# Graph network forward pass: edge convolutions, typed attention and edge MLP

A Trainium2 kernel in raw Bass, and a series of changes to it. Each change is traced through the code, then its result is given.

Node stages walk 56 tiles of 896 nodes in 28 pairs: SP loads half `h`, DVE, PE and ACT compute, and ACT stores, with load and output buffers doubled by `h` while scratch tiles such as `y`, `xc` and `sq` are shared. Edge stages walk 392 tiles of 128 edges; most gather node rows, sum those that share a target with a matmul, and scatter the totals with an accumulating DMA. Engines are ordered only by semaphores. A `Signal` keeps a `base` that `close` advances by the increments of a finished stage, so that the waits of the next stage count on from there. A `Chain` makes DVE wait for its own linked instructions one by one.

## The inputs

The reference program's inputs, by name, type and shape:

~~~text
x: float32 [50000, 64]
src: int32 [50000]
dst: int32 [50000]
edge_attr_32: float32 [50000, 32]
edge_type_2: int32 [50000]
edge_type_9: int32 [50000]
node_type_2: int32 [50000]
L0_gnn_weights: float32 [3, 18, 64, 64]
L0_gnn_biases: float32 [3, 18, 64]
L1_gnn_W1: float32 [64, 128]
L1_gnn_b1: float32 [128]
L1_gnn_g1: float32 [128]
L1_gnn_be1: float32 [128]
L1_gnn_W2: float32 [128, 64]
L1_gnn_b2: float32 [64]
L1_gnn_g2: float32 [64]
L1_gnn_be2: float32 [64]
L1_gnn_W3: float32 [64, 64]
L1_gnn_b3: float32 [64]
L2_gnn_Wk: float32 [2, 64, 64]
L2_gnn_Wq: float32 [2, 64, 64]
L2_gnn_Wv: float32 [2, 64, 64]
L2_gnn_Wa: float32 [2, 64, 64]
L2_gnn_Ratt: float32 [4, 2, 16, 16]
L2_gnn_Rmsg: float32 [4, 2, 16, 16]
L2_gnn_pri: float32 [4, 2]
L2_gnn_skip: float32 [2]
L3_gnn_u: float32 [16, 64]
L3_gnn_W1: float32 [96, 128]
L3_gnn_b1: float32 [128]
L3_gnn_W2: float32 [128, 64]
L3_gnn_b2: float32 [64]
L3_gnn_W3: float32 [192, 64]
L3_gnn_b3: float32 [64]
L3_gnn_W4: float32 [64, 64]
L3_gnn_b4: float32 [64]
~~~

## The kernel

This version passes the check below. Parts that the changes do not touch are left out, as marked.

~~~python
from contextlib import ExitStack
import concourse.bass as bass
from concourse import mybir
ALU = mybir.AluOpType
ACT = mybir.ActivationFunctionType
F32 = mybir.dt.float32
I32 = mybir.dt.int32
AX = mybir.AxisListType.X
P = 128
N = 50000
D = 64
G7 = 7
SN = G7 * P
NJ = -(-N // SN)
NP = NJ * SN
NT = NP // P
ET = NP // P
EP = ET * P
NR = NP + P
R9 = 9
NPAIR = 5
VALID_LAST = N - (NJ - 1) * SN
HEADS, HD = 4, 16
FE = 32
EPS = 1e-5
LEAK = 0.01
LOWEST = -3.0e38
class Signal:
    def __init__(self, nc, ctx, name):
        self.sem = ctx.enter_context(nc.semaphore(name))
        self.base = 0
    def at(self, n):
        return n + self.base if self.base else n
    def close(self, n):
        self.base += n
class Chain:
    def __init__(self, steps):
        self.steps, self.per, self.n, self.loops = steps, 0, 0, 0
    def turn(self, i):
        if isinstance(i, int) and i == 0:
            self.first = True
        else:
            if self.first:
                self.per, self.first = self.n, False
        self.i, self.n = i, 0
    def link(self, eng, ins):
        self.n += 1
        ins.then_inc(self.steps.sem, 1)
        eng.wait_ge(self.steps.sem, self.steps.at(self.i * self.per + self.n))
    def close(self, turns):
        per = self.n if self.first else self.per
        assert self.first or self.n == self.per
        self.steps.close(per * turns)
def turns(eng, count, body):
    body(0)
    if count > 1:
        with eng.Fori(1, count) as i:
            body(i)
class Env:
    pass
def node_view(table, j, width=None):
    return table[bass.ts(j, SN), :].rearrange("(q p) d -> p q d", p=P)
def bc(ap, n=D):
    return ap.unsqueeze(2).to_broadcast([ap.shape[0], ap.shape[1], n])
def layernorm_relu(nc, g, dve, chain, n, x, xc, sq, st, out):
    s = g.ns
    total, mean, ssq, std, rstd = (st[:, k] for k in range(5))
    chain.link(dve, nc.vector.tensor_reduce(total, x, AX, ALU.add))
    chain.link(dve, nc.vector.tensor_scalar(mean, total, 1.0 / D, None, ALU.mult))
    chain.link(dve, nc.vector.tensor_tensor(xc, x, bc(mean), ALU.subtract))
    chain.link(dve, nc.vector.tensor_tensor(sq, xc, xc, ALU.mult))
    nc.vector.tensor_reduce(ssq, sq, AX, ALU.add).then_inc(s.squares.sem, 1)
    dve.wait_ge(s.root.sem, s.root.at(n + 1))
    chain.link(dve, nc.vector.reciprocal(rstd, std))
    chain.link(dve, nc.vector.tensor_tensor(sq, xc, bc(rstd), ALU.mult))
    return nc.vector.tensor_scalar(out, sq, 0.0, None, ALU.max)
def deviation(nc, g, act, n, st):
    s = g.ns
    act.wait_ge(s.squares.sem, s.squares.at(n + 1))
    nc.scalar.activation(st[:, 3], st[:, 2], ACT.Sqrt, scale=1.0 / D, bias=g.eps[:, 0:1]).then_inc(s.root.sem, 1)
def node_programs(nc, g, block, loads, stores, nl, ns):
    s = g.ns
    @block.sync
    def _(sp):
        def pair(i):
            for h in range(2):
                if not isinstance(i, int):
                    sp.wait_ge(s.stored[h].sem, s.stored[h].at(16 * ns * i)).then_inc(g.sp_gate, 1)
                for dst, src in loads(2 * i + h, h):
                    sp.dma_start(dst, src).then_inc(s.loaded[h].sem, 16)
        turns(sp, NJ // 2, pair)
        for h in range(2):
            sp.wait_ge(s.stored[h].sem, s.stored[h].at(16 * ns * (NJ // 2)))
def node_close(s, nl, ns):
    for h in range(2):
        s.loaded[h].close(16 * nl * (NJ // 2))
        s.stored[h].close(16 * ns * (NJ // 2))
def stage_norm(nc, g, name, first, acc_in, relu_only=False):
    s = g.ns
    with ExitStack() as ctx:
        sb = lambda n, sh, d=F32: ctx.enter_context(nc.sbuf_tensor(f"{name}_{n}", sh, d))
# ... lines 102 to 114 left out
        def _(dve):
            def pair(i):
                chain.turn(i)
                for h in range(2):
# ... lines 119 to 123 left out
                    else:
                        cur = inp[h][:, 0]
                        for k in range(1, len(acc_in)):
                            chain.link(dve, nc.vector.tensor_tensor(xc[:], cur, inp[h][:, k], ALU.add))
                            cur = xc[:]
                        last = nc.vector.tensor_scalar(out[h][:], cur, 0.0, None, ALU.max)
                    last.then_inc(s.ready.sem, 1)
                    dve.wait_ge(s.ready.sem, s.ready.at(2 * i + h + 1))
            turns(dve, NJ // 2, pair)
        @block.scalar
        def _(act):
            def pair(i):
                for h in range(2):
                    j = 2 * i + h
                    if first:
                        deviation(nc, g, act, j, st)
                    act.wait_ge(s.ready.sem, s.ready.at(j + 1))
                    act.dma_start(node_view(g.T0, j), out[h][:]).then_inc(s.stored[h].sem, 16)
                    for a in zeroed:
                        act.dma_start(node_view(a, j), g.zeros[:, 0:G7 * D].rearrange("p (q d) -> p q d", q=G7)).then_inc(s.stored[h].sem, 16)
                    if first:
                        act.dma_start(g.acc68[bass.ts(j, SN), :].rearrange("(p q) d -> p (q d)", p=P), g.zeros[:, 0:G7 * (D + HEADS)]).then_inc(s.stored[h].sem, 16)
                        act.dma_start(g.count[bass.ts(j, SN), :].rearrange("(p q) d -> p (q d)", p=P), g.zeros[:, 0:G7]).then_inc(s.stored[h].sem, 16)
                        act.dma_start(g.high[bass.ts(j, SN), :].rearrange("(p q) d -> p (q d)", p=P), g.lowest[:, 0:G7 * HEADS]).then_inc(s.stored[h].sem, 16)
            turns(act, NJ // 2, pair)
# ... lines 149 to 154 left out
def stage_first_residual(nc, g):
    s = g.ns
    name = "n2"
    with ExitStack() as ctx:
        sb = lambda n, sh, d=F32: ctx.enter_context(nc.sbuf_tensor(f"{name}_{n}", sh, d))
# ... lines 160 to 170 left out
        def _(dve):
            def pair(i):
                chain.turn(i)
                for h in range(2):
# ... lines 175 to 178 left out
                    for k in range(1, na):
                        chain.link(dve, nc.vector.tensor_tensor(y[:], cur, inp[h][:, 1 + k], ALU.add))
                        cur = y[:]
                    chain.link(dve, nc.vector.tensor_tensor(x1[h][:], cur, inp[h][:, 0], ALU.add))
                    chain.link(dve, layernorm_relu(nc, g, dve, chain, 2 * i + h, x1[h][:], xc[:], sq[:], st, y[:]))
                    nc.vector.tensor_tensor(out[h][:], y[:], bc(g.dinv[:, bass.ts(2 * i + h, G7)]), ALU.mult).then_inc(s.ready.sem, 1)
                    dve.wait_ge(s.ready.sem, s.ready.at(2 * i + h + 1))
            turns(dve, NJ // 2, pair)
        @block.scalar
        def _(act):
            def pair(i):
                for h in range(2):
                    j = 2 * i + h
                    deviation(nc, g, act, j, st)
                    act.wait_ge(s.ready.sem, s.ready.at(2 * i + h + 1))
                    act.dma_start(node_view(g.X, j), x1[h][:]).then_inc(s.stored[h].sem, 16)
                    act.dma_start(node_view(g.T0, j), out[h][:]).then_inc(s.stored[h].sem, 16)
                    for a in g.acc:
                        act.dma_start(node_view(a, j), g.zeros[:, 0:G7 * D].rearrange("p (q d) -> p q d", q=G7)).then_inc(s.stored[h].sem, 16)
            turns(act, NJ // 2, pair)
# ... lines 199 to 202 left out
def stage_conv_stats(nc, g, name, channels):
    s = g.ns
    HALF = SN // 2
    with ExitStack() as ctx:
        sb = lambda n, sh, d=F32: ctx.enter_context(nc.sbuf_tensor(f"{name}_{n}", sh, d))
        pb = lambda n, sh: ctx.enter_context(nc.psum_tensor(f"{name}_{n}", sh, F32))
# ... lines 209 to 307 left out
def stage_conv_next(nc, g, name, channels, weight):
    s = g.ns
    with ExitStack() as ctx:
        sb = lambda n, sh, d=F32: ctx.enter_context(nc.sbuf_tensor(f"{name}_{n}", sh, d))
        pb = lambda n, sh: ctx.enter_context(nc.psum_tensor(f"{name}_{n}", sh, F32))
# ... lines 313 to 321 left out
        def _(act):
            def pair(i):
                for h in range(2):
                    n = 2 * i + h
                    act.wait_ge(s.loaded[h].sem, s.loaded[h].at(16 * nl * (i + 1)))
                    if h or not isinstance(i, int):
                        act.wait_ge(s.half.sem, s.half.at(n))
                    nc.scalar.activation(lin[:], ut[h][:], ACT.Identity, bias=g.bn[0:channels, 1:2], scale=g.bn[0:channels, 0:1]).then_inc(s.ready.sem, 1)
                    act.wait_ge(s.out.sem, s.out.at(n + 1))
                    act.dma_start(node_view(g.T0, n), out[h][:]).then_inc(s.stored[h].sem, 16)
            turns(act, NJ // 2, pair)
# ... lines 333 to 347 left out
        def _(pe):
            def pair(i):
                for h in range(2):
                    n = 2 * i + h
                    pe.wait_ge(s.half.sem, s.half.at(n + 1))
                    if h or not isinstance(i, int):
                        pe.wait_ge(s.out.sem, s.out.at(n))
                    for q in range(G7):
                        mm = nc.tensor.matmul(v_ps[:, q], z[:, bass.ts(q, P)], weight, start=True, stop=True)
                    mm.then_inc(s.product.sem, 1)
            turns(pe, NJ // 2, pair)
# ... lines 359 to 361 left out
def stage_typed(nc, g):
    s = g.ns
    name = "n7"
    with ExitStack() as ctx:
        sb = lambda n, sh, d=F32: ctx.enter_context(nc.sbuf_tensor(f"{name}_{n}", sh, d))
        pb = lambda n, sh: ctx.enter_context(nc.psum_tensor(f"{name}_{n}", sh, F32))
# ... lines 368 to 381 left out
        def _(dve):
            def pair(i):
                chain.turn(i)
                for h in range(2):
# ... lines 386 to 389 left out
                    L = lambda ins: chain.link(dve, ins)
# ... lines 391 to 396 left out
                    L(layernorm_relu(nc, g, dve, chain, n, y[:], xc[:], sq[:], st, hh[:]))
                    if h or not isinstance(i, int):
                        dve.wait_ge(s.turned.sem, s.turned.at(2 * n))
                    L(nc.vector.tensor_tensor(typed[:, :, 1], hh[:], bc(g.type1[:, cols]), ALU.mult))
                    nc.vector.tensor_tensor(typed[:, :, 0], hh[:], typed[:, :, 1], ALU.subtract).then_inc(s.ready.sem, 1)
                    L(nc.vector.tensor_tensor(sq[:], hh[:], bc(g.beta[:, cols]), ALU.mult))
                    nc.vector.tensor_tensor(xo[h][:], y[:], sq[:], ALU.add).then_inc(s.out.sem, 1)
                    dve.wait_ge(s.out.sem, s.out.at(n + 1))
                    dve.wait_ge(s.product.sem, s.product.at(G7 * n + 1))
            turns(dve, NJ // 2, pair)
        @block.tensor
        def _(pe):
            def pair(i):
                for h in range(2):
                    n = 2 * i + h
                    pe.wait_ge(s.ready.sem, s.ready.at(n + 1))
                    if h or not isinstance(i, int):
                        pe.wait_ge(s.half.sem, s.half.at(2 * n))
                    for k in range(2):
                        for q in range(4 * k, min(G7, 4 * k + 4)):
                            mm = nc.tensor.matmul(t_ps[k][:, q % 4], typed[:, q].rearrange("p t d -> p (t d)"), g.ident[:], start=True, stop=True)
                        mm.then_inc(s.turned.sem, 1)
                    for q in range(G7):
                        pe.wait_ge(s.half.sem, s.half.at(2 * n + q // 4 + 1))
                        if q >= 4:
                            pe.wait_ge(s.out2.sem, s.out2.at(G7 * n + q - 3))
                        elif h or not isinstance(i, int):
                            pe.wait_ge(s.out2.sem, s.out2.at(G7 * n))
                        nc.tensor.matmul(o_ps[q % 4][:], typed_t[:, q], g.wqkv[:], start=True, stop=True).then_inc(s.product.sem, 1)
            turns(pe, NJ // 2, pair)
        @block.scalar
        def _(act):
            def pair(i):
                for h in range(2):
                    n = 2 * i + h
                    deviation(nc, g, act, n, st)
                    for k in range(2):
                        act.wait_ge(s.turned.sem, s.turned.at(2 * n + k + 1))
                        if k == 0 and (h or not isinstance(i, int)):
                            act.wait_ge(s.product.sem, s.product.at(G7 * n))
                        m = min(G7, 4 * k + 4) - 4 * k
                        nc.scalar.activation(typed_t[:, 4 * k:4 * k + m], t_ps[k][:, 0:m], ACT.Copy).then_inc(s.half.sem, 1)
                    if not isinstance(i, int):
                        act.wait_ge(s.stored[h].sem, s.stored[h].at(16 * ns * i))
                    for q in range(G7):
                        act.wait_ge(s.product.sem, s.product.at(G7 * n + q + 1))
                        nc.scalar.activation(q_out[h][:, q], o_ps[q % 4][:, 0:D], ACT.Copy)
                        nc.scalar.activation(kv_out[h][:, q], o_ps[q % 4][:, D:5 * D], ACT.Copy).then_inc(s.out2.sem, 1)
                    act.wait_ge(s.out2.sem, s.out2.at(G7 * n + G7))
                    act.wait_ge(s.out.sem, s.out.at(n + 1))
                    act.dma_start(node_view(g.X, n), xo[h][:]).then_inc(s.stored[h].sem, 16)
                    act.dma_start(node_view(g.Q, n), q_out[h][:]).then_inc(s.stored[h].sem, 16)
                    act.dma_start(node_view(g.KV, n), kv_out[h][:]).then_inc(s.stored[h].sem, 16)
                    for a in g.acc[0:2]:
                        act.dma_start(node_view(a, n), g.zeros[:, 0:G7 * D].rearrange("p (q d) -> p q d", q=G7)).then_inc(s.stored[h].sem, 16)
            turns(act, NJ // 2, pair)
    chain.close(NJ // 2)
    node_close(s, nl, ns)
    s.ready.close(NJ)
    s.out.close(NJ)
    s.turned.close(2 * NJ)
    s.half.close(2 * NJ)
    s.squares.close(NJ)
    s.root.close(NJ)
    for sig in (s.product, s.out2):
        sig.close(G7 * NJ)
def stage_attended(nc, g):
    s = g.ns
    name = "n8"
    with ExitStack() as ctx:
        sb = lambda n, sh, d=F32: ctx.enter_context(nc.sbuf_tensor(f"{name}_{n}", sh, d))
        pb = lambda n, sh: ctx.enter_context(nc.psum_tensor(f"{name}_{n}", sh, F32))
# ... lines 469 to 481 left out
        def _(dve):
            def pair(i):
                chain.turn(i)
                for h in range(2):
                    n = 2 * i + h
                    L = lambda ins: chain.link(dve, ins)
# ... lines 488 to 495 left out
                    L(nc.vector.tensor_tensor(typed[:, :, 1], y[:], bc(g.type1[:, cols]), ALU.mult))
                    nc.vector.tensor_tensor(typed[:, :, 0], y[:], typed[:, :, 1], ALU.subtract).then_inc(s.ready.sem, 1)
                    dve.wait_ge(s.product.sem, s.product.at(n + 1))
                    L(nc.vector.tensor_tensor(xc[:], o_ps[:], bc(g.alpha[:, cols]), ALU.mult))
                    if not isinstance(i, int):
                        dve.wait_ge(s.stored[h].sem, s.stored[h].at(16 * ns * i))
                    L(nc.vector.tensor_tensor(xo[h][:], xc[:], x_in[h][:], ALU.add))
                    layernorm_relu(nc, g, dve, chain, n, xo[h][:], xc[:], sq[:], st, out[h][:]).then_inc(s.out.sem, 1)
                    dve.wait_ge(s.out.sem, s.out.at(n + 1))
            turns(dve, NJ // 2, pair)
        @block.tensor
        def _(pe):
            def pair(i):
                for h in range(2):
                    n = 2 * i + h
                    pe.wait_ge(s.ready.sem, s.ready.at(n + 1))
                    for k in range(2):
                        for q in range(4 * k, min(G7, 4 * k + 4)):
                            mm = nc.tensor.matmul(t_ps[k][:, q % 4], typed[:, q].rearrange("p t d -> p (t d)"), g.ident[:], start=True, stop=True)
                        mm.then_inc(s.turned.sem, 1)
                    for q in range(G7):
                        pe.wait_ge(s.half.sem, s.half.at(2 * n + q // 4 + 1))
                        mm = nc.tensor.matmul(o_ps[:, q], typed_t[:, q], g.wa[:], start=True, stop=True)
                    mm.then_inc(s.product.sem, 1)
            turns(pe, NJ // 2, pair)
        @block.scalar
        def _(act):
            def pair(i):
                for h in range(2):
                    n = 2 * i + h
                    for k in range(2):
                        act.wait_ge(s.turned.sem, s.turned.at(2 * n + k + 1))
                        m = min(G7, 4 * k + 4) - 4 * k
                        nc.scalar.activation(typed_t[:, 4 * k:4 * k + m], t_ps[k][:, 0:m], ACT.Copy).then_inc(s.half.sem, 1)
                    deviation(nc, g, act, n, st)
                    act.wait_ge(s.out.sem, s.out.at(n + 1))
                    act.dma_start(node_view(g.X, n), xo[h][:]).then_inc(s.stored[h].sem, 16)
                    act.dma_start(node_view(g.T0, n), out[h][:]).then_inc(s.stored[h].sem, 16)
            turns(act, NJ // 2, pair)
# ... lines 535 to 540 left out
def stage_last(nc, g):
    s = g.ns
    name = "n9"
    HALF = SN // 2
    with ExitStack() as ctx:
        sb = lambda n, sh, d=F32: ctx.enter_context(nc.sbuf_tensor(f"{name}_{n}", sh, d))
        pb = lambda n, sh: ctx.enter_context(nc.psum_tensor(f"{name}_{n}", sh, F32))
# ... lines 548 to 561 left out
        def _(dve):
            def pair(i):
                chain.turn(i)
                for h in range(2):
                    n = 2 * i + h
                    L = lambda ins: chain.link(dve, ins)
                    dve.wait_ge(s.loaded[h].sem, s.loaded[h].at(16 * nl * (i + 1)))
                    L(nc.vector.tensor_tensor(y[:], inp[h][:, 0], inp[h][:, 1], ALU.add))
                    nc.vector.tensor_tensor(both[h][:, :, 1], y[:], bc(g.rcount[:, bass.ts(n, G7)]), ALU.mult).then_inc(s.ready.sem, 1)
                    dve.wait_ge(s.product.sem, s.product.at(2 * n + 2))
                    L(nc.vector.tensor_tensor(y[:], o_ps[:], g.b34[:].unsqueeze(1).to_broadcast([P, G7, D]), ALU.add))
                    if not isinstance(i, int):
                        dve.wait_ge(s.stored[h].sem, s.stored[h].at(16 * ns * i))
                    nc.vector.tensor_tensor(out[h][:], y[:], x_in[h][:], ALU.add).then_inc(s.out.sem, 1)
                    dve.wait_ge(s.out.sem, s.out.at(n + 1))
            turns(dve, NJ // 2, pair)
        @block.tensor
        def _(pe):
            def pair(i):
                for h in range(2):
                    n = 2 * i + h
                    pe.wait_ge(s.ready.sem, s.ready.at(n + 1))
                    for q in range(G7):
                        mm = nc.tensor.matmul(t_ps[q // 4][:, bass.ts(q % 4, P)], both[h][:, q].rearrange("p t d -> p (t d)"), g.ident[:], start=True, stop=True)
                    mm.then_inc(s.turned.sem, 1)
                    pe.wait_ge(s.half.sem, s.half.at(2 * n + 1))
                    for k in range(2):
                        mm = nc.tensor.matmul(h_ps[k][:], g.w33[:], both_t[:, k * HALF:(k + 1) * HALF], start=True, stop=True)
                    mm.then_inc(s.product.sem, 1)
                    pe.wait_ge(s.half.sem, s.half.at(2 * n + 2))
                    for q in range(G7):
                        mm = nc.tensor.matmul(o_ps[:, q], hid[:, bass.ts(q, P)], g.w34[:], start=True, stop=True)
                    mm.then_inc(s.product.sem, 1)
            turns(pe, NJ // 2, pair)
        @block.scalar
        def _(act):
            def pair(i):
                for h in range(2):
                    n = 2 * i + h
                    act.wait_ge(s.turned.sem, s.turned.at(n + 1))
                    nc.scalar.activation(both_t[:, 0:4 * P], t_ps[0][:], ACT.Copy)
                    nc.scalar.activation(both_t[:, 4 * P:SN], t_ps[1][:, 0:3 * P], ACT.Copy).then_inc(s.half.sem, 1)
                    act.wait_ge(s.product.sem, s.product.at(2 * n + 1))
                    for k in range(2):
# ... lines 606 to 617 left out
def general_transform_edges(nc, env, layer):
    g = env
    with ExitStack() as ctx:
        sb = lambda n, s, d=F32: ctx.enter_context(nc.sbuf_tensor(f"ge{layer}_{n}", s, d))
        pb = lambda n, s: ctx.enter_context(nc.psum_tensor(f"ge{layer}_{n}", s, F32))
# ... lines 623 to 627 left out
        s = g.gs
        block = ctx.enter_context(nc.Block())
        @block.sync
        def _(sp):
            def tile(i):
                if not isinstance(i, int):
                    sp.wait_ge(s.scattered[0].sem, s.scattered[0].at(16 * i)).then_inc(g.sp_gate, 1)
                    sp.wait_ge(s.scattered[1].sem, s.scattered[1].at(16 * i)).then_inc(g.sp_gate, 1)
                e = bass.ts(i, P)
                sp.dma_start(edge_i[:], g.edge_i[e, :]).then_inc(s.loaded.sem, 16)
                sp.dma_start(lead[:], g.lead[e, :]).then_inc(s.loaded.sem, 16)
                sp.dma_start(rows[:], g.edge_rows[:, e].partition_broadcast(P)).then_inc(s.loaded.sem, 16)
                sp.dma_start(cols[:], g.edge_cols[e, :]).then_inc(s.loaded.sem, 16)
            turns(sp, ET, tile)
            for d in range(2):
                sp.wait_ge(s.scattered[d].sem, s.scattered[d].at(16 * ET))
        @block.gpsimd
        def _(pool):
            def tile(i):
                pool.wait_ge(s.loaded.sem, s.loaded.at(64 * i + 64)).then_inc(s.gate.sem, 1)
                for d in range(2):
                    pool.indirect_dma_start(out=far[:, d], out_offset=None, in_=g.T0[:], in_offset=bass.IndirectOffsetOnAxis(
                        ap=edge_i[:, d:d + 1], axis=0)).then_inc(s.gathered[d].sem, 16)
                for d in range(2):
                    pool.wait_ge(s.summed.sem, s.summed.at(2 * i + d + 1)).then_inc(s.gate.sem, 1)
                    pool.indirect_dma_start(out=g.acc[d][:], out_offset=bass.IndirectOffsetOnAxis(ap=lead[:, d:d + 1], axis=0),
                                            in_=total[:, d], in_offset=None, compute_op=ALU.add).then_inc(s.scattered[d].sem, 16)
            turns(pool, ET, tile)
        @block.tensor
# ... lines 657 to 686 left out
        def _(act):
            def tile(i):
                for d in range(2):
                    act.wait_ge(s.product.sem, s.product.at(2 * i + d + 1))
                    nc.scalar.activation(msg[:], msg_ps[:], ACT.Copy).then_inc(s.msg.sem, 1)
                    act.wait_ge(s.joined.sem, s.joined.at(2 * i + d + 1))
                    nc.scalar.activation(total[:, d], total_ps[:], ACT.Copy).then_inc(s.summed.sem, 1)
            turns(act, ET, tile)
    for d in range(2):
# ... lines 696 to 700 left out
def general_sum_edges(nc, env, name, table, out, width, mlp=False, count=False):
    g = env
    with ExitStack() as ctx:
        sb = lambda n, s, d=F32: ctx.enter_context(nc.sbuf_tensor(f"{name}_{n}", s, d))
        pb = lambda n, s: ctx.enter_context(nc.psum_tensor(f"{name}_{n}", s, F32))
# ... lines 706 to 712 left out
        loads = 5 if mlp else 4
        block = ctx.enter_context(nc.Block())
        @block.sync
        def _(sp):
            def tile(i):
                if not isinstance(i, int):
                    sp.wait_ge(s.scattered[0].sem, s.scattered[0].at(16 * i)).then_inc(g.sp_gate, 1)
                e = bass.ts(i, P)
                sp.dma_start(edge_i[:], g.edge_i[e, :]).then_inc(s.loaded.sem, 16)
                sp.dma_start(lead[:], g.lead[e, :]).then_inc(s.loaded.sem, 16)
                sp.dma_start(rows[:], g.edge_rows[:, e].partition_broadcast(P)).then_inc(s.loaded.sem, 16)
                sp.dma_start(cols[:], g.edge_cols[e, :]).then_inc(s.loaded.sem, 16)
                if mlp:
                    sp.dma_start(feat[:], g.feat_t[:, e]).then_inc(s.loaded.sem, 16)
            turns(sp, ET, tile)
            sp.wait_ge(s.scattered[0].sem, s.scattered[0].at(16 * ET))
        @block.gpsimd
        def _(pool):
            def tile(i):
                pool.wait_ge(s.loaded.sem, s.loaded.at(16 * loads * (i + 1))).then_inc(s.gate.sem, 1)
                if not count:
                    pool.indirect_dma_start(out=far[:], out_offset=None, in_=table[:], in_offset=bass.IndirectOffsetOnAxis(
                        ap=edge_i[:, 0:1], axis=0)).then_inc(s.gathered[0].sem, 16)
                pool.wait_ge(s.summed.sem, s.summed.at(i + 1)).then_inc(s.gate.sem, 1)
                pool.indirect_dma_start(out=out[:], out_offset=bass.IndirectOffsetOnAxis(ap=lead[:, 0:1], axis=0),
                                        in_=total[:], in_offset=None, compute_op=ALU.add).then_inc(s.scattered[0].sem, 16)
            turns(pool, ET, tile)
        @block.tensor
# ... lines 741 to 757 left out
        def _(dve):
            def tile(i):
                dve.wait_ge(s.loaded.sem, s.loaded.at(16 * loads * (i + 1)))
                nc.vector.tensor_scalar(same[:], rows[:, 1], cols[:, 1:2], None, ALU.is_equal).then_inc(s.masked.sem, 1)
                if mlp:
                    dve.wait_ge(s.turned.sem, s.turned.at(3 * i + 3))
                    nc.vector.tensor_tensor(msg[:], msg_ps[:], g.b32[:], ALU.add).then_inc(s.msg.sem, 1)
            turns(dve, ET, tile)
        @block.scalar
        def _(act):
            def tile(i):
                if mlp:
                    act.wait_ge(s.loaded.sem, s.loaded.at(16 * loads * (i + 1)))
                    act.wait_ge(s.turned.sem, s.turned.at(3 * i + 1))
                    nc.scalar.activation(far_sb[:], far_t[:], ACT.Copy).then_inc(s.msg.sem, 1)
                    act.wait_ge(s.turned.sem, s.turned.at(3 * i + 2))
                    nc.scalar.activation(hid[:], hid_ps[:], ACT.Relu, bias=g.b31[:, 0:1]).then_inc(s.msg.sem, 1)
                act.wait_ge(s.joined.sem, s.joined.at(i + 1))
                nc.scalar.activation(total[:], total_ps[:], ACT.Copy).then_inc(s.summed.sem, 1)
            turns(act, ET, tile)
# ... lines 778 to 786 left out
def general_scores(nc, env):
    g = env
    with ExitStack() as ctx:
        sb = lambda n, s, d=F32: ctx.enter_context(nc.sbuf_tensor(f"gs_{n}", s, d))
        pb = lambda n, s: ctx.enter_context(nc.psum_tensor(f"gs_{n}", s, F32))
# ... lines 792 to 800 left out
        def _(sp):
            def tile(i):
                if not isinstance(i, int):
                    sp.wait_ge(s.scattered[0].sem, s.scattered[0].at(16 * i)).then_inc(g.sp_gate, 1)
                e = bass.ts(i, P)
                sp.dma_start(edge_i[:], g.edge_i[e, :]).then_inc(s.loaded.sem, 16)
                sp.dma_start(lead[:], g.lead[e, :]).then_inc(s.loaded.sem, 16)
                sp.dma_start(rows[:], g.edge_rows[:, e].partition_broadcast(P)).then_inc(s.loaded.sem, 16)
                sp.dma_start(cols[:], g.edge_cols[e, :]).then_inc(s.loaded.sem, 16)
            turns(sp, ET, tile)
            sp.wait_ge(s.scattered[0].sem, s.scattered[0].at(16 * ET))
# ... lines 812 to 828 left out
        def _(pe):
            def tile(i):
                pe.wait_ge(s.masked.sem, s.masked.at(i + 1))
                nc.tensor.matmul(spread[:], g.ones[:], diag[:], start=True, stop=True).then_inc(s.turned.sem, 1)
            turns(pe, ET, tile)
# ... lines 834 to 860 left out
def general_attend(nc, env):
    g = env
    with ExitStack() as ctx:
        sb = lambda n, s, d=F32: ctx.enter_context(nc.sbuf_tensor(f"gv_{n}", s, d))
        pb = lambda n, s: ctx.enter_context(nc.psum_tensor(f"gv_{n}", s, F32))
# ... lines 866 to 873 left out
        def _(sp):
            def tile(i):
                if not isinstance(i, int):
                    sp.wait_ge(s.scattered[0].sem, s.scattered[0].at(16 * i)).then_inc(g.sp_gate, 1)
                e = bass.ts(i, P)
                sp.dma_start(edge_i[:], g.edge_i[e, :]).then_inc(s.loaded.sem, 16)
                sp.dma_start(lead[:], g.lead[e, :]).then_inc(s.loaded.sem, 16)
                sp.dma_start(rows[:], g.edge_rows[:, e].partition_broadcast(P)).then_inc(s.loaded.sem, 16)
                sp.dma_start(cols[:], g.edge_cols[e, :]).then_inc(s.loaded.sem, 16)
            turns(sp, ET, tile)
            sp.wait_ge(s.scattered[0].sem, s.scattered[0].at(16 * ET))
# ... lines 885 to 899 left out
        def _(pe):
            def tile(i):
                pe.wait_ge(s.masked.sem, s.masked.at(i + 1))
                nc.tensor.matmul(total_ps[:], same[:], msg[:], start=True, stop=True).then_inc(s.joined.sem, 1)
            turns(pe, ET, tile)
# ... lines 905 to 920 left out
        def _(act):
            def tile(i):
                act.wait_ge(s.turned.sem, s.turned.at(i + 1))
                nc.scalar.activation(msg[:, D:D + HEADS], less[:], ACT.Exp).then_inc(s.msg.sem, 1)
                act.wait_ge(s.joined.sem, s.joined.at(i + 1))
                nc.scalar.activation(total[:], total_ps[:], ACT.Copy).then_inc(s.summed.sem, 1)
            turns(act, ET, tile)
# ... lines 928 to 934 left out
def setup_constants(nc, g, inp):
    with ExitStack() as ctx:
        sb = lambda n, s, d=F32: ctx.enter_context(nc.sbuf_tensor(f"su_{n}", s, d))
        pb = lambda n, s: ctx.enter_context(nc.psum_tensor(f"su_{n}", s, F32))
        sem = lambda n: ctx.enter_context(nc.semaphore(f"su_{n}"))
# ... lines 940 to 946 left out
        QR = NT // 4
# ... lines 948 to 953 left out
        NW = [0]
        block = ctx.enter_context(nc.Block())
        @block.sync
        def _(sp):
# ... lines 958 to 964 left out
            W, B = inp["L0_gnn_weights"], inp["L0_gnn_biases"]
# ... lines 966 to 1016 left out
        def _(pool):
            pool.iota(g.pid_i[:], pattern=[[0, 1]], base=0, channel_multiplier=1).then_inc(g.pool_made, 1)
            pool.iota(g.iota_i[:], pattern=[[1, 3 * P]], base=0, channel_multiplier=0).then_inc(g.pool_made, 1)
            pool.memset(g.ident[:], 0.0)
            pool.memset(g.ones[:], 1.0)
            pool.memset(g.before[:], 1.0).then_inc(g.pool_made, 1)
            pool.wait_ge(g.pool_made, 3)
            pool.affine_select(out=g.ident[:], in_=g.ident[:], compare_op=ALU.not_equal, fill=1.0, base=0,
                               pattern=[[-1, P]], channel_multiplier=1).then_inc(g.pool_made, 1)
            pool.affine_select(out=g.before[:], in_=g.before[:], compare_op=ALU.is_gt, fill=0.0, base=0,
                               pattern=[[-1, P]], channel_multiplier=1).then_inc(g.pool_made, 1)
        @block.vector
        def _(v):
            nc.vector.memset(g.zeros[:], 0.0)
            nc.vector.memset(g.eps[:], EPS)
            nc.vector.memset(g.w0[:].rearrange("p a b c d -> p (a b c d)"), 0.0)
            nc.vector.memset(rel[:].rearrange("p a b c -> p (a b c)"), 0.0).then_inc(zeroed, 1)
            nc.vector.memset(g.lowest[:], LOWEST).then_inc(zeroed, 1)
            c = [0]
            def step(ins):
                c[0] += 1
                ins.then_inc(dve, 1)
                v.wait_ge(dve, c[0])
            for j in range(NPAIR):
# ... lines 1041 to 1067 left out
        def _(pe):
            pe.wait_ge(made, 2)
            pe.wait_ge(g.pool_made, 5)
            for t in range(2):
                for k, wt in enumerate((kt, vt)):
                    for r in range(2):
                        rhs = relk[:, r] if k == 0 else rel[:, 1, r]
                        nc.tensor.matmul(fold_ps[64 * t:64 * t + 64, r, k], wt[:, t], rhs, start=True, stop=True)
            nc.tensor.matmul(c_ps[:], w33u[:], u0[:], start=True, stop=True)
            for a in range(4):
                mm = nc.tensor.matmul(t_ps[:, a], nt_f[:, a], g.ident[0:QR, 0:QR], start=True, stop=True)
            mm.then_inc(pe_done, 1)
        @block.scalar
        def _(act):
            act.wait_ge(weights_in, 16 * NW[0])
            nc.scalar.activation(sig[:], skip[:], ACT.Sigmoid).then_inc(act_done, 1)
            act.wait_ge(pe_done, 1)
            nc.scalar.activation(g.wqkv[:, D:5 * D], fold_ps[:].rearrange("p a b c -> p (a b c)"), ACT.Copy)
def find_leaders(nc, g):
    with ExitStack() as ctx:
        sb = lambda n, s, d=F32: ctx.enter_context(nc.sbuf_tensor(f"fl_{n}", s, d))
        s = g.ns
        U = 8
# ... lines 1091 to 1095 left out
        lead_i = [sb(f"lead_i{h}", [P, U, 2], I32) for h in range(2)]
        TURNS = ET // U
        assert TURNS * U == ET and TURNS % 2 == 1
        chain = Chain(s.chain)
        block = ctx.enter_context(nc.Block())
        def pairs(eng, body):
            body(0, 0, 0)
            body(1, 0, 1)
            with eng.Fori(1, TURNS // 2) as i:
                body(2 * i, i, 0)
                body(2 * i + 1, i, 1)
            body(TURNS - 1, TURNS // 2, 0)
        @block.sync
        def _(sp):
            def turn(n, i, h):
                first = isinstance(i, int) and i == 0
                if not first:
                    sp.wait_ge(s.ready.sem, s.ready.at(n - 1)).then_inc(g.sp_gate, 1)
                e = bass.ts(n, U * P)
                sp.dma_start(rows[h][:], g.edge_rows[0:2, e].partition_broadcast(P)).then_inc(s.loaded[h].sem, 16)
                sp.dma_start(cols[h][:], g.edge_cols[e, :].rearrange("(u p) c -> p u c", p=P)).then_inc(s.loaded[h].sem, 16)
            pairs(sp, turn)
            sp.wait_ge(s.stored[0].sem, s.stored[0].at(16 * (TURNS // 2 + 1)))
            sp.wait_ge(s.stored[1].sem, s.stored[1].at(16 * (TURNS // 2)))
        @block.vector
        def _(dve):
            def turn(n, i, h):
                first = isinstance(i, int) and i == 0
                dve.wait_ge(s.loaded[h].sem, s.loaded[h].at(32 * (i + 1)))
                if not first:
                    dve.wait_ge(s.stored[h].sem, s.stored[h].at(16 * i))
                chain.turn(n)
                for u in range(U):
                    for d in range(2):
                        chain.link(dve, nc.vector.tensor_scalar(same[:], rows[h][:, 1 - d, u * P:(u + 1) * P], cols[h][:, u, 1 - d:2 - d],
                                                                None, ALU.is_equal))
                        chain.link(dve, nc.vector.tensor_tensor_reduce(junk[:], same[:], g.before[:], 1.0, 0.0, ALU.mult, ALU.add,
# ... lines 1133 to 1136 left out
                chain.link(dve, last)
                chain.link(dve, nc.vector.tensor_tensor(move[:], move[:], later[:], ALU.mult))
                for d in range(2):
                    last = nc.vector.tensor_tensor(lead_f[:, :, d], cols[h][:, :, 1 - d], move[:, :, d], ALU.add)
                chain.link(dve, last)
                nc.vector.tensor_copy(lead_i[h][:], lead_f[:]).then_inc(s.ready.sem, 1)
                dve.wait_ge(s.ready.sem, s.ready.at(n + 1))
            pairs(dve, turn)
        @block.scalar
        def _(act):
            def turn(n, i, h):
                first = isinstance(i, int) and i == 0
                act.wait_ge(s.ready.sem, s.ready.at(n + 1))
                act.dma_start(g.lead[bass.ts(n, U * P), :].rearrange("(u p) c -> p u c", p=P), lead_i[h][:]).then_inc(s.stored[h].sem, 16)
            pairs(act, turn)
# ... lines 1152 to 1157 left out
def degrees(nc, g):
    with ExitStack() as ctx:
        QR = NT // 4
        rows = ctx.enter_context(nc.sbuf_tensor("dg_rows", [QR, 4, P], F32))
        count = ctx.enter_context(nc.sbuf_tensor("dg_count", [P, NT], F32))
        most, root = (ctx.enter_context(nc.sbuf_tensor(f"dg_{n}", [P, NT], F32)) for n in ("most", "root"))
        t_ps = ctx.enter_context(nc.psum_tensor("dg_ps", [P, 4, QR], F32))
        rooted = ctx.enter_context(nc.semaphore("dg_rooted"))
        read, turned, dve = (ctx.enter_context(nc.semaphore(f"dg_{n}")) for n in ("read", "turned", "dve"))
        block = ctx.enter_context(nc.Block())
        @block.sync
        def _(sp):
            sp.dma_start(rows[:], g.count[0:NP, :].rearrange("(a b p) o -> b a (p o)", a=4, p=P)).then_inc(read, 16)
        @block.tensor
        def _(pe):
            pe.wait_ge(read, 16)
            for a in range(4):
                mm = nc.tensor.matmul(t_ps[:, a], rows[:, a], g.ident[0:QR, 0:QR], start=True, stop=True)
            mm.then_inc(turned, 1)
        @block.vector
        def _(v):
            v.wait_ge(turned, 1)
            nc.vector.tensor_copy(count[:], t_ps[:].rearrange("p a b -> p (a b)")).then_inc(dve, 1)
            v.wait_ge(dve, 1)
            nc.vector.tensor_scalar(most[:], count[:], 1.0, None, ALU.max).then_inc(dve, 1)
            v.wait_ge(dve, 2)
            nc.vector.reciprocal(g.rcount[:], most[:])
            v.wait_ge(rooted, 1)
            nc.vector.reciprocal(g.dinv[:], root[:])
        @block.scalar
        def _(act):
            act.wait_ge(dve, 1)
            nc.scalar.activation(root[:], count[:], ACT.Sqrt, bias=g.ones[:, 0:1]).then_inc(rooted, 1)
def program(nc, inp, out):
    with ExitStack() as ctx:
        g = Env()
        sb = lambda n, s, d=F32: ctx.enter_context(nc.sbuf_tensor(n, s, d))
        dram = lambda n, s, d=F32: nc.dram_tensor(n, s, d, kind="Internal").ap()
# ... lines 1196 to 1213 left out
        g.w31x, g.w31e, g.b31, g.w32, g.b32 = sb("w31x", [D, P]), sb("w31e", [FE, P]), sb("b31", [P, 1]), sb("w32", [P, D]), sb("b32", [P, D])
        g.w33, g.c3, g.w34, g.b34 = sb("w33", [P, D]), sb("c3", [D, 1]), sb("w34", [D, D]), sb("b34", [P, D])
        g.type1, g.alpha, g.beta, g.dinv, g.rcount = (sb(n, [P, NT]) for n in ("type1", "alpha", "beta", "dinv", "rcount"))
        g.sp_gate = ctx.enter_context(nc.semaphore("sp_gate"))
        g.pool_made = ctx.enter_context(nc.semaphore("pool_made"))
        g.ns, g.gs = Env(), Env()
        sg = lambda n: Signal(nc, ctx, n)
        n_, e_ = g.ns, g.gs
        n_.ready = sg("n_ready")
        n_.out = sg("n_out")
        n_.out2 = sg("n_out2")
        n_.turned = sg("n_turned")
        n_.half = sg("n_half")
        n_.product = sg("n_product")
        n_.chain = sg("n_chain")
        n_.stat = sg("n_stat")
        n_.squares = sg("n_squares")
        n_.root = sg("n_root")
        g.ns.loaded = [Signal(nc, ctx, f"n_loaded{h}") for h in range(2)]
        g.ns.stored = [Signal(nc, ctx, f"n_stored{h}") for h in range(2)]
        e_.loaded = sg("g_loaded")
        e_.gate = sg("g_gate")
        e_.summed = sg("g_summed")
        e_.turned = sg("g_turned")
        e_.masked = sg("g_masked")
        e_.product = sg("g_product")
        e_.msg = sg("g_msg")
        e_.joined = sg("g_joined")
        e_.chain = sg("g_chain")
        g.gs.gathered = [Signal(nc, ctx, f"g_gathered{d}") for d in range(3)]
        g.gs.scattered = [Signal(nc, ctx, f"g_scattered{d}") for d in range(2)]
        setup_constants(nc, g, inp)
        find_leaders(nc, g)
        stage_norm(nc, g, "n0", True, [])
        general_sum_edges(nc, g, "gc", None, g.count, 1, count=True)
# ... lines 1249 to 1267 left out
def kernel(**inputs):
# ... lines 1269 to 1287 left out
    for n, v in lay.items():
        arrays[f"in_{n}"] = np.ascontiguousarray(v)
        inp[n] = nc.dram_tensor(f"in_{n}", v.shape, mb.dt.from_np(v.dtype), kind="ExternalInput").ap()
    out = nc.dram_tensor("out", (NP, D), mb.dt.float32, kind="ExternalOutput").ap()
# ... lines 1292 to 1295 left out
~~~

## The check

Each version is built for the chip and then run in the instruction-level simulator with its race detector on. The run must end, and the outputs must be finite and agree with the reference within bounds. A version can fail by a data race (a PSUM bank conflict among them), a semaphore race, a deadlock, NaN or inf, wrong values, a read of memory that it has not written, or a refusal by the build. The simulator fills memory that was never written with NaN and refuses most reads of bytes that still belong to an earlier tile.

## Change 1, to the kernel above

~~~diff
--- before.py
+++ after.py
@@ -34,8 +34,8 @@
     def close(self, n):
         self.base += n
 class Chain:
-    def __init__(self, steps):
-        self.steps, self.per, self.n, self.loops = steps, 0, 0, 0
+    def __init__(self, signal):
+        self.signal, self.per, self.n, self.loops = signal, 0, 0, 0
     def turn(self, i):
         if isinstance(i, int) and i == 0:
             self.first = True
@@ -45,12 +45,12 @@
         self.i, self.n = i, 0
     def link(self, eng, ins):
         self.n += 1
-        ins.then_inc(self.steps.sem, 1)
-        eng.wait_ge(self.steps.sem, self.steps.at(self.i * self.per + self.n))
+        ins.then_inc(self.signal.sem, 1)
+        eng.wait_ge(self.signal.sem, self.signal.at(self.i * self.per + self.n))
     def close(self, turns):
         per = self.n if self.first else self.per
         assert self.first or self.n == self.per
-        self.steps.close(per * turns)
+        self.signal.close(per * turns)
 def turns(eng, count, body):
     body(0)
     if count > 1:
@@ -128,7 +128,6 @@
                             cur = xc[:]
                         last = nc.vector.tensor_scalar(out[h][:], cur, 0.0, None, ALU.max)
                     last.then_inc(s.ready.sem, 1)
-                    dve.wait_ge(s.ready.sem, s.ready.at(2 * i + h + 1))
             turns(dve, NJ // 2, pair)
         @block.scalar
         def _(act):
@@ -182,7 +181,6 @@
                     chain.link(dve, nc.vector.tensor_tensor(x1[h][:], cur, inp[h][:, 0], ALU.add))
                     chain.link(dve, layernorm_relu(nc, g, dve, chain, 2 * i + h, x1[h][:], xc[:], sq[:], st, y[:]))
                     nc.vector.tensor_tensor(out[h][:], y[:], bc(g.dinv[:, bass.ts(2 * i + h, G7)]), ALU.mult).then_inc(s.ready.sem, 1)
-                    dve.wait_ge(s.ready.sem, s.ready.at(2 * i + h + 1))
             turns(dve, NJ // 2, pair)
         @block.scalar
         def _(act):
@@ -400,9 +398,10 @@
                     L(nc.vector.tensor_tensor(typed[:, :, 1], hh[:], bc(g.type1[:, cols]), ALU.mult))
                     nc.vector.tensor_tensor(typed[:, :, 0], hh[:], typed[:, :, 1], ALU.subtract).then_inc(s.ready.sem, 1)
                     L(nc.vector.tensor_tensor(sq[:], hh[:], bc(g.beta[:, cols]), ALU.mult))
-                    nc.vector.tensor_tensor(xo[h][:], y[:], sq[:], ALU.add).then_inc(s.out.sem, 1)
-                    dve.wait_ge(s.out.sem, s.out.at(n + 1))
-                    dve.wait_ge(s.product.sem, s.product.at(G7 * n + 1))
+                    L(nc.vector.tensor_tensor(xo[h][:], y[:], sq[:], ALU.add))
+                    for q in range(G7):
+                        dve.wait_ge(s.product.sem, s.product.at(G7 * n + q + 1))
+                        nc.vector.tensor_copy(q_out[h][:, q], o_ps[q % 4][:, 0:D]).then_inc(s.out.sem, 1)
             turns(dve, NJ // 2, pair)
         @block.tensor
         def _(pe):
@@ -419,8 +418,10 @@
                     for q in range(G7):
                         pe.wait_ge(s.half.sem, s.half.at(2 * n + q // 4 + 1))
                         if q >= 4:
+                            pe.wait_ge(s.out.sem, s.out.at(G7 * n + q - 3))
                             pe.wait_ge(s.out2.sem, s.out2.at(G7 * n + q - 3))
                         elif h or not isinstance(i, int):
+                            pe.wait_ge(s.out.sem, s.out.at(G7 * n))
                             pe.wait_ge(s.out2.sem, s.out2.at(G7 * n))
                         nc.tensor.matmul(o_ps[q % 4][:], typed_t[:, q], g.wqkv[:], start=True, stop=True).then_inc(s.product.sem, 1)
             turns(pe, NJ // 2, pair)
@@ -440,10 +441,9 @@
                         act.wait_ge(s.stored[h].sem, s.stored[h].at(16 * ns * i))
                     for q in range(G7):
                         act.wait_ge(s.product.sem, s.product.at(G7 * n + q + 1))
-                        nc.scalar.activation(q_out[h][:, q], o_ps[q % 4][:, 0:D], ACT.Copy)
                         nc.scalar.activation(kv_out[h][:, q], o_ps[q % 4][:, D:5 * D], ACT.Copy).then_inc(s.out2.sem, 1)
+                    act.wait_ge(s.out.sem, s.out.at(G7 * n + G7))
                     act.wait_ge(s.out2.sem, s.out2.at(G7 * n + G7))
-                    act.wait_ge(s.out.sem, s.out.at(n + 1))
                     act.dma_start(node_view(g.X, n), xo[h][:]).then_inc(s.stored[h].sem, 16)
                     act.dma_start(node_view(g.Q, n), q_out[h][:]).then_inc(s.stored[h].sem, 16)
                     act.dma_start(node_view(g.KV, n), kv_out[h][:]).then_inc(s.stored[h].sem, 16)
@@ -453,7 +453,6 @@
     chain.close(NJ // 2)
     node_close(s, nl, ns)
     s.ready.close(NJ)
-    s.out.close(NJ)
     s.turned.close(2 * NJ)
     s.half.close(2 * NJ)
     s.squares.close(NJ)
@@ -1217,29 +1216,12 @@
         g.sp_gate = ctx.enter_context(nc.semaphore("sp_gate"))
         g.pool_made = ctx.enter_context(nc.semaphore("pool_made"))
         g.ns, g.gs = Env(), Env()
-        sg = lambda n: Signal(nc, ctx, n)
-        n_, e_ = g.ns, g.gs
-        n_.ready = sg("n_ready")
-        n_.out = sg("n_out")
-        n_.out2 = sg("n_out2")
-        n_.turned = sg("n_turned")
-        n_.half = sg("n_half")
-        n_.product = sg("n_product")
-        n_.chain = sg("n_chain")
-        n_.stat = sg("n_stat")
-        n_.squares = sg("n_squares")
-        n_.root = sg("n_root")
+        for n in ("ready", "out", "out2", "turned", "half", "product", "chain", "stat", "squares", "root"):
+            g.ns.__dict__[n] = Signal(nc, ctx, f"n_{n}")
         g.ns.loaded = [Signal(nc, ctx, f"n_loaded{h}") for h in range(2)]
         g.ns.stored = [Signal(nc, ctx, f"n_stored{h}") for h in range(2)]
-        e_.loaded = sg("g_loaded")
-        e_.gate = sg("g_gate")
-        e_.summed = sg("g_summed")
-        e_.turned = sg("g_turned")
-        e_.masked = sg("g_masked")
-        e_.product = sg("g_product")
-        e_.msg = sg("g_msg")
-        e_.joined = sg("g_joined")
-        e_.chain = sg("g_chain")
+        for n in ("loaded", "gate", "summed", "turned", "masked", "product", "msg", "joined", "chain"):
+            g.gs.__dict__[n] = Signal(nc, ctx, f"g_{n}")
         g.gs.gathered = [Signal(nc, ctx, f"g_gathered{d}") for d in range(3)]
         g.gs.scattered = [Signal(nc, ctx, f"g_scattered{d}") for d in range(2)]
         setup_constants(nc, g, inp)
~~~

The change renames a field of `Chain`, builds the signals in loops, drops DVE's closing waits on `s.ready` in `stage_norm` and `stage_first_residual`, and moves the `q_out` copies of `stage_typed` to DVE, counted on `s.out`. Two things are to be checked: whether DVE's next turn overwrites only buffers whose last accesses are ordered before it, and whether `s.out.base` matches the semaphore's count when `stage_attended` begins.

In the summing branch of `stage_norm`, DVE writes `xc` with `chain.link(dve, nc.vector.tensor_tensor(xc[:], cur, inp[h][:, k], ALU.add))`, and `last` then reads it as `cur`. `xc` has no index `h`, so both halves share it. `last` increments `s.ready` and is no link of the chain, so the chain's latest wait covers only the add before it. The loads of tile 1 give no order, since SP waits on `s.stored` only when `i` is not an int. The Trainium skill, "VectorE: DVE Perf Modes", says that the drain between two DVE ops is no data-visibility fence. Tile 1's add therefore writes `xc` unordered against tile 0's read.

`s.out` now rises 7 * 56 = 392 times in `stage_typed`, and its close is gone, so `stage_attended` would start with a base 392 too low. DVE and ACT would also read one `o_ps` bank unordered, and `y` in `stage_first_residual` has lost its wait like `xc`. The calls of these stages are left out; taken in the order of their definitions, the summing `stage_norm` comes first, so `xc` is met first.

Verdict: it fails with a data race.

Result: the version failed with a data race.

~~~text
RaceCondition: Single-core race (core 0)
WRITE(n10_xc) without proper synchronization with prior op READ(n10_xc) which is DVE instruction #9064, but this WRITE is only synchronized with DVE instructions through #9063.
Prior Instruction I-1622 : DVE TensorScalarPtr wait:S[n_chain]>=2101 out=[dt.float32@n10_out0_set:[[448, 128], [1, 448]]] in=[dt.float32@n10_xc_set:[[448, 128], [1, 448]], 0] op0=AluOpType.max reverse0=False op1=AluOpType.bypass reverse1=False apply_transpose=False is_tensor_scalar_addr=False is_scalar_tensor_tensor=False is_tensor_tensor_scan=False negate_second_output=False  update:S[n_ready]++1
[cut]
~~~

## Change 2, to the kernel above

This one passes the check and is taken as given; later changes start from it.

~~~diff
--- before.py
+++ after.py
@@ -34,8 +34,8 @@
     def close(self, n):
         self.base += n
 class Chain:
-    def __init__(self, steps):
-        self.steps, self.per, self.n, self.loops = steps, 0, 0, 0
+    def __init__(self, signal):
+        self.signal, self.per, self.n, self.loops = signal, 0, 0, 0
     def turn(self, i):
         if isinstance(i, int) and i == 0:
             self.first = True
@@ -45,12 +45,12 @@
         self.i, self.n = i, 0
     def link(self, eng, ins):
         self.n += 1
-        ins.then_inc(self.steps.sem, 1)
-        eng.wait_ge(self.steps.sem, self.steps.at(self.i * self.per + self.n))
+        ins.then_inc(self.signal.sem, 1)
+        eng.wait_ge(self.signal.sem, self.signal.at(self.i * self.per + self.n))
     def close(self, turns):
         per = self.n if self.first else self.per
         assert self.first or self.n == self.per
-        self.steps.close(per * turns)
+        self.signal.close(per * turns)
 def turns(eng, count, body):
     body(0)
     if count > 1:
@@ -1217,29 +1217,12 @@
         g.sp_gate = ctx.enter_context(nc.semaphore("sp_gate"))
         g.pool_made = ctx.enter_context(nc.semaphore("pool_made"))
         g.ns, g.gs = Env(), Env()
-        sg = lambda n: Signal(nc, ctx, n)
-        n_, e_ = g.ns, g.gs
-        n_.ready = sg("n_ready")
-        n_.out = sg("n_out")
-        n_.out2 = sg("n_out2")
-        n_.turned = sg("n_turned")
-        n_.half = sg("n_half")
-        n_.product = sg("n_product")
-        n_.chain = sg("n_chain")
-        n_.stat = sg("n_stat")
-        n_.squares = sg("n_squares")
-        n_.root = sg("n_root")
+        for n in ("ready", "out", "out2", "turned", "half", "product", "chain", "stat", "squares", "root"):
+            g.ns.__dict__[n] = Signal(nc, ctx, f"n_{n}")
         g.ns.loaded = [Signal(nc, ctx, f"n_loaded{h}") for h in range(2)]
         g.ns.stored = [Signal(nc, ctx, f"n_stored{h}") for h in range(2)]
-        e_.loaded = sg("g_loaded")
-        e_.gate = sg("g_gate")
-        e_.summed = sg("g_summed")
-        e_.turned = sg("g_turned")
-        e_.masked = sg("g_masked")
-        e_.product = sg("g_product")
-        e_.msg = sg("g_msg")
-        e_.joined = sg("g_joined")
-        e_.chain = sg("g_chain")
+        for n in ("loaded", "gate", "summed", "turned", "masked", "product", "msg", "joined", "chain"):
+            g.gs.__dict__[n] = Signal(nc, ctx, f"g_{n}")
         g.gs.gathered = [Signal(nc, ctx, f"g_gathered{d}") for d in range(3)]
         g.gs.scattered = [Signal(nc, ctx, f"g_scattered{d}") for d in range(2)]
         setup_constants(nc, g, inp)
~~~

## Change 3, on top of change 2

~~~diff
--- before.py
+++ after.py
@@ -631,8 +631,8 @@
         def _(sp):
             def tile(i):
                 if not isinstance(i, int):
-                    sp.wait_ge(s.scattered[0].sem, s.scattered[0].at(16 * i)).then_inc(g.sp_gate, 1)
-                    sp.wait_ge(s.scattered[1].sem, s.scattered[1].at(16 * i)).then_inc(g.sp_gate, 1)
+                    sp.wait_ge(s.scattered[0].sem, s.scattered[0].at(16 * i))
+                    sp.wait_ge(s.scattered[1].sem, s.scattered[1].at(16 * i))
                 e = bass.ts(i, P)
                 sp.dma_start(edge_i[:], g.edge_i[e, :]).then_inc(s.loaded.sem, 16)
                 sp.dma_start(lead[:], g.lead[e, :]).then_inc(s.loaded.sem, 16)
@@ -716,7 +716,7 @@
         def _(sp):
             def tile(i):
                 if not isinstance(i, int):
-                    sp.wait_ge(s.scattered[0].sem, s.scattered[0].at(16 * i)).then_inc(g.sp_gate, 1)
+                    sp.wait_ge(s.scattered[0].sem, s.scattered[0].at(16 * i))
                 e = bass.ts(i, P)
                 sp.dma_start(edge_i[:], g.edge_i[e, :]).then_inc(s.loaded.sem, 16)
                 sp.dma_start(lead[:], g.lead[e, :]).then_inc(s.loaded.sem, 16)
~~~

The change removes the increment of `g.sp_gate` from SP's waits on `s.scattered` in `general_transform_edges` and `general_sum_edges`, and keeps the waits themselves. Two things are to be checked: whether the plain waits still hold every reload of `edge_i`, `lead`, `rows` and `cols` behind the scatters of the previous tile, and whether no wait anywhere depends on the count of `g.sp_gate`.

Each scatter adds 16 to `s.scattered[d]`, and SP still waits for `s.scattered[0].at(16 * i)`, in `general_transform_edges` also for `s.scattered[1].at(16 * i)`, before tile `i` issues its loads. After `i` tiles that threshold is the full sum of all `i` earlier scatters, so the reads of `lead` and `total` are finished. The Trainium skill, "DMA: Bandwidth & Descriptors", says that a semaphore wait is made by the issuing sequencer before dispatch. The four loads stand behind the waits in SP's program, at the same thresholds as in the version it starts from, so none is issued earlier.

`g.sp_gate` is a bare semaphore without a `base`; apart from its creation, every printed use of it is a `.then_inc(g.sp_gate, 1)` on one of SP's waits, and no printed line waits for it. What follows a reload is released by `s.loaded`: Pool waits for `s.loaded.at(64 * i + 64)` in one function and `16 * loads * (i + 1)` in the other, where DVE waits for the same. These counts come from the load DMAs, 64 per tile or 80 with `mlp`, and the removed increments enter none of them. The ordering stays whole.

Verdict: it passes the check.

Result: the version passed the check.

## Change 4, on top of change 2

~~~diff
--- before.py
+++ after.py
@@ -400,9 +400,10 @@
                     L(nc.vector.tensor_tensor(typed[:, :, 1], hh[:], bc(g.type1[:, cols]), ALU.mult))
                     nc.vector.tensor_tensor(typed[:, :, 0], hh[:], typed[:, :, 1], ALU.subtract).then_inc(s.ready.sem, 1)
                     L(nc.vector.tensor_tensor(sq[:], hh[:], bc(g.beta[:, cols]), ALU.mult))
-                    nc.vector.tensor_tensor(xo[h][:], y[:], sq[:], ALU.add).then_inc(s.out.sem, 1)
-                    dve.wait_ge(s.out.sem, s.out.at(n + 1))
-                    dve.wait_ge(s.product.sem, s.product.at(G7 * n + 1))
+                    L(nc.vector.tensor_tensor(xo[h][:], y[:], sq[:], ALU.add))
+                    for q in range(G7):
+                        dve.wait_ge(s.product.sem, s.product.at(G7 * n + q + 1))
+                        nc.vector.tensor_copy(q_out[h][:, q], o_ps[q % 4][:, 0:D]).then_inc(s.out.sem, 1)
             turns(dve, NJ // 2, pair)
         @block.tensor
         def _(pe):
@@ -419,8 +420,10 @@
                     for q in range(G7):
                         pe.wait_ge(s.half.sem, s.half.at(2 * n + q // 4 + 1))
                         if q >= 4:
+                            pe.wait_ge(s.out.sem, s.out.at(G7 * n + q - 3))
                             pe.wait_ge(s.out2.sem, s.out2.at(G7 * n + q - 3))
                         elif h or not isinstance(i, int):
+                            pe.wait_ge(s.out.sem, s.out.at(G7 * n))
                             pe.wait_ge(s.out2.sem, s.out2.at(G7 * n))
                         nc.tensor.matmul(o_ps[q % 4][:], typed_t[:, q], g.wqkv[:], start=True, stop=True).then_inc(s.product.sem, 1)
             turns(pe, NJ // 2, pair)
@@ -440,10 +443,9 @@
                         act.wait_ge(s.stored[h].sem, s.stored[h].at(16 * ns * i))
                     for q in range(G7):
                         act.wait_ge(s.product.sem, s.product.at(G7 * n + q + 1))
-                        nc.scalar.activation(q_out[h][:, q], o_ps[q % 4][:, 0:D], ACT.Copy)
                         nc.scalar.activation(kv_out[h][:, q], o_ps[q % 4][:, D:5 * D], ACT.Copy).then_inc(s.out2.sem, 1)
+                    act.wait_ge(s.out.sem, s.out.at(G7 * n + G7))
                     act.wait_ge(s.out2.sem, s.out2.at(G7 * n + G7))
-                    act.wait_ge(s.out.sem, s.out.at(n + 1))
                     act.dma_start(node_view(g.X, n), xo[h][:]).then_inc(s.stored[h].sem, 16)
                     act.dma_start(node_view(g.Q, n), q_out[h][:]).then_inc(s.stored[h].sem, 16)
                     act.dma_start(node_view(g.KV, n), kv_out[h][:]).then_inc(s.stored[h].sem, 16)
@@ -453,12 +455,11 @@
     chain.close(NJ // 2)
     node_close(s, nl, ns)
     s.ready.close(NJ)
-    s.out.close(NJ)
     s.turned.close(2 * NJ)
     s.half.close(2 * NJ)
     s.squares.close(NJ)
     s.root.close(NJ)
-    for sig in (s.product, s.out2):
+    for sig in (s.product, s.out, s.out2):
         sig.close(G7 * NJ)
 def stage_attended(nc, g):
     s = g.ns
~~~

The change moves the `q_out` copies of `stage_typed` from ACT to DVE, counts them on `s.out`, makes PE and ACT wait for those counts, and closes `s.out` by `G7 * NJ`. Two things are to be checked: whether the accesses of DVE, ACT and PE to each `o_ps[q % 4]` are properly ordered, and whether DVE rewrites `q_out[h]` only after its earlier store has finished.

DVE waits for `s.product.at(G7 * n + q + 1)` and then copies `o_ps[q % 4][:, 0:D]`. ACT waits for the very same count and then copies `o_ps[q % 4][:, D:5 * D]`. PE is ordered behind both: from `q` = 4 it waits for `q - 3` increments of `s.out` and of `s.out2` in the tile, which cover the copies of the matmul that last filled the buffer. Between the two readers there is nothing. DVE has no wait on `s.out2`, and ACT waits on `s.out` only after its seven copies. One row of `o_ps` is 320 fp32, or 1280 bytes, inside one 2 KiB bank. The Trainium skill, "PSUM — Partial Sum Buffer", counts two engines reading one bank and quadrant at once as a collision, disjoint columns included, with wrong data. One matmul releases both copies at tile 0, `q` = 0.

For `q_out[h]`, SP reloads half `h` only after `s.stored[h].at(16 * ns * i)`, a count that includes its earlier stores. The new close of 7 * 56 = 392 also equals the increments. The order is lost between the two readers of `o_ps`.

Verdict: it fails with a data race.

Result: the version failed with a data race.

~~~text
PsumBankConflict: PSUM bank conflict (core 0): Activation READ(n7_o_ps0) and the earlier DVE READ(n7_o_ps0) both use PSUM bank 2, partitions 0-31, and nothing orders them: the earlier instruction is DVE instruction #22868 and engine Activation is only synchronized with DVE instructions through #22865. Two engines may not access one 2048-byte PSUM bank within the same 32-partition quadrant at the same time, reads included and whether or not their bytes overlap (here partitions 0-127 on DVE and 0-127 on Activation): the bank is one single-ported RAM per partition and the hardware does not arbitrate. On trn2 the NEFF runs to completion and NRT reports TRAINIUM_NC_ERROR_TYPE_PSUM_COLLISION (NRT_EXEC_COMPLETED_WITH_ERR, code 1004), a colliding read can return corrupted data and a colliding Activation or DVE write is mostly dropped; measured for every pairing of a PE write, an Activation read or write and a DVE read or write in one block, clean across quadrants and across banks. Order the two with a semaphore wait, or put them on different banks. (neuron-cc's scheduler fences such pairs, in a pass concourse does not run; Tile serializes the accesses to each PSUM bank.)
[cut]
~~~
